# A change to a kernel

A Trainium2 kernel in raw Bass. Each change is traced through the code before it is run; then its result is given, and at the end why.

## The inputs

From the reference program:

~~~python
kernel_name = 'mk_vit_tower_cls_d1_tok_img768_r4_b27b77'
~~~

The reference program's inputs, by name, type and shape:

~~~text
x: float32 [64, 3, 224, 224]
cls_tok: float32 [1, 1, 192]
L0_tok_W_proj: float32 [192, 768]
L0_tok_b_proj: float32 [192]
L0_attn_wq: float32 [4, 192, 192]
L0_attn_wk: float32 [4, 192, 192]
L0_attn_wv: float32 [4, 192, 192]
L0_attn_wo: float32 [4, 192, 192]
L0_attn_w_gate: float32 [192, 768]
L0_attn_w_up: float32 [192, 768]
L0_ffn_gate_w: float32 [192, 4]
L0_ffn_gate_b: float32 [4]
L0_ffn_gate_center: float32 [4]
L0_ffn_w1: float32 [4, 192, 768]
L0_ffn_b1: float32 [4, 768]
L0_ffn_w2: float32 [4, 768, 192]
L0_ffn_b2: float32 [4, 192]
~~~

## The kernel

This version passes the check below. Parts that the changes do not touch are left out, as marked.

~~~python
from contextlib import ExitStack
import concourse.bass as bass
from concourse import mybir
F32 = mybir.dt.float32
F16 = mybir.dt.float16
ALU = mybir.AluOpType
ACT = mybir.ActivationFunctionType
AX_X = mybir.AxisListType.X
IMGS = 64
PAIR = 2
STEPS = IMGS // PAIR
TOK = 197
TP = PAIR * TOK
D = 192
KB = 96
DB = D // KB
PATCH = 768
PKT = PATCH // 128
E = 4
HD = 16
G = E * D // KB
HG = KB // HD
HU = HG // 2
HP = HG // 2
KS, QS = 3, 2
VW = 2 * HD + 1
WIN = 64
HID = 768
HM = HID // 128
ROWS = (128, TOK - 128)
QW = (0, 128)
KW0 = (0, TOK - 2 * 69)
KWN = (128, 138)
UNITS = G * 8
WSCALE = 256.0
INV = 1.0 / WSCALE
DVE_SHIFTS = (3,)
MASKED = 61440.0
MASK_ID = 16384.0
LN_EPS = 1e-5
def tile_of(tt):
    half, img = tt // 2, tt % 2
    return half, img, TOK * img + 128 * half, ROWS[half]
def unit_of(u):
    return u // 8, u // 4 % 2, u // 2 % 2, u % 2
def twos_of(g):
    return [(0, 3, 3 * (g // 3), g % 3)] if g < 6 else [(0, 2, 6, g - 6), (2, 1, g, 2)]
def vit_layer(nc, x_t, wp, tok_bias, wqkv, wo, wgu, gate_w, gate_bc, w1, b1, w2, b2, ident, mask_id,
              masks, out):
    with ExitStack() as ctx:
        def sb(name, shape, dt=F32):
            return ctx.enter_context(nc.sbuf_tensor(name, shape, dt))
        def sem(name):
            return ctx.enter_context(nc.semaphore(name))
# ... lines 55 to 65 left out
        ident_s = sb("ident_s", [128, 128])
        mask_id_s = sb("mask_id_s", [128, 128], F16)
        masks_s = sb("masks_s", [128, HU * sum(KWN)], F16)
        x_s = sb("x_s", [128, 2, PKT, TP], F16)
        h_next = sb("h_next", [128, 4, D])
        h = sb("h", [128, 4, D])
        z = sb("z", [128, 4, 256])
        zt1 = sb("zt1", [128, 3, TP], F16)
        zt2 = sb("zt2", [128, 3, TP], F16)
        stats = sb("stats", [128, 4, 6])
        mv = sb("mv", [128, 4, 2])
        veps = sb("veps", [128, 4])
        rstd = sb("rstd", [128, 4])
        power = sb("power", [128, 4])
        qt_f, kt_f = sb("qt_f", [128, 2 * G * TP], F16), sb("kt_f", [128, 2 * G * TP], F16)
        stacks_f = sb("stacks_f", [128, (KS * HG + QS * HP) * TP], F16)
        v_f = sb("v_f", [128, PAIR * 3 * E * 12 * VW], F16)
        qt = qt_f[0:KB].rearrange("p (g s t) -> p g s t", s=2, g=G)
        kt = kt_f[0:KB].rearrange("p (g s t) -> p g s t", s=2, g=G)
        ot = qt_f[:].rearrange("p (e c t) -> p e c t", e=E, c=4)
        kst = stacks_f[0:KB, 0:KS * HG * TP].rearrange("p (b h t) -> p b h t", b=KS, h=HG)
        qst = stacks_f[0:KB, KS * HG * TP:].rearrange("p (b h t) -> p b h t", b=QS, h=HP)
        v = v_f[:].rearrange("p (i n h c) -> p i n h c", i=PAIR, n=3, h=E * 12)
        XR, PR = 3, 4
        p_s = sb("p_s", [128, XR * HU * KWN[1]])
        sig = p_s[:, 0:4 * D].rearrange("p (t d) -> p t d", t=4)
        smin = sb("smin", [128, XR, HU])
        pt_f = sb("pt_f", [128, PR * 2 * HU * KWN[1]], F16)
        pt = pt_f[:].rearrange("p (r s n) -> p r s n", r=PR, s=2)
        gated = pt_f[:, 0:8 * D].bitcast(F32).rearrange("p (t d) -> p t d", t=4)
        o_raw = sb("o_raw", [128, 2, PAIR, HG, VW])
        o_rcp = sb("o_rcp", [128, 2, PAIR, HG, 1])
        o_e = sb("o_e", [128, 2, 4, 256])
        lg = sb("lg", [128, 4, E])
        top = sb("top", [128, 4, 1])
        onehot = sb("onehot", [128, 4, E])
        onehot_inv = sb("onehot_inv", [128, 4, E])
        oht = sb("oht", [E, TP], F16)
        GR = 3
        gel = sb("gel", [128, GR, TP])
        ht_f = sb("ht_f", [128, 2 * HM * TP], F16)
        ht = ht_f[:].rearrange("p (s m t) -> p s m t", s=2, m=HM)
        x_raw = ht_f[:].bitcast(F32).rearrange("p (k t) -> p k t", k=PKT)
        acc = sb("acc", [128, 4, D])
        bank = [ctx.enter_context(nc.psum_tensor(f"bank{n}", [128, 512], F32)) for n in range(8)]
# ... lines 111 to 116 left out
        merge_mm = sem("merge_mm")
        names = """patch_mm embedded z1_ready z2_ready z1t_mm z1t_hi z1t_lo z2t_mm z2t_hi z2t_lo var_ready rstd_ready
            proj_mm proj_hi proj_lo v_dup stacked0 stacked1 stacked2 scores_mm min_ready shifted p_ready pt_mm pt_hi pt_lo pv_mm
            o_copied o_summed o_rcp_ready o_twice o_ready ot_mm ot_hi ot_lo gu_mm sig_ready dve_own h_moved
            lg_mm onehot_ready oht_mm oht_ready b2_mm acc_ready hid_mm gel_ready ht_hi ht_lo ht_lo_dve ffn_mm
            x_hi x_lo""".split()
        S = {n: sem(n) for n in names}
# ... lines 124 to 126 left out
        stage_a = v_f[:].bitcast(F32)
        stage_b = stacks_f[:].bitcast(F32)
        merge_a = qt_f[0:KB].bitcast(F32)
        merge_b = kt_f[0:KB].bitcast(F32)
        wo_raw = merge_a[:, 0:DB * E * 256].rearrange("p (k e i) -> p k e i", k=DB, e=E)
        wgu_raw = merge_b[:, 0:G * 2 * D].rearrange("p (g n) -> p g n", g=G)
        def flat(t, part, rows):
            a = t[0:rows, part]
            n = len(a.shape)
            return a if n == 2 else a.rearrange({3: "p a b -> p (a b)", 4: "p a b c -> p (a b c)"}[n])
# ... lines 137 to 148 left out
        D_PASSES = ((0, 0, 0), (0, 0, 1), (1, 0, 0), (0, 1, 2), (1, 1, 2))
        def product(psum, passes):
            for n, (stat, mov) in enumerate(passes):
                mm = nc.tensor.matmul(psum, stat, mov, start=(n == 0), stop=(n == len(passes) - 1))
            return mm
        PATCH_BANK, PATCH_PARTS = 7, 3
        def patch_psum(tt):
            return bank[PATCH_BANK][0:tile_of(tt)[3], D * (tt % 2):D * (tt % 2) + D]
        def patch_part(pe, n):
            tt, part = divmod(n, PATCH_PARTS)
            _, _, c0, rows = tile_of(tt)
            if part == 0 and tt == 2:
                pe.wait_ge(S["embedded"], 1)
            passes = [(x_s[:, s, k, c0:c0 + rows], wp_s[:, m, k, :])
                      for k in range(PKT) for s, m in ((0, 0), (0, 1), (1, 0))]
            size = len(passes) // PATCH_PARTS
            for p in range(size * part, size * part + size):
                mm = nc.tensor.matmul(patch_psum(tt), *passes[p], start=(p == 0), stop=(p == len(passes) - 1))
            if part == PATCH_PARTS - 1:
                mm.then_inc(S["patch_mm"], 1)
        def turn(pe, z, ready, b0, done):
            for tt in range(4):
                _, _, c0, rows = tile_of(tt)
                if ready:
                    pe.wait_ge(S[ready], tt + 1)
                for blk in range(2):
                    mm = nc.tensor.transpose(bank[b0 + blk][:, c0:c0 + rows],
                                             z[0:rows, tt, 128 * blk:128 * blk + 128], ident_s[0:rows, 0:rows])
            mm.then_inc(S[done], 1)
        def high_of(act, b0, target, done, his):
            act.wait_ge(S[done], 1)
            for blk in range(2):
                nc.scalar.copy(target[:, 2 * blk, :], bank[b0 + blk][:, 0:TP]).then_inc(S[his], 1)
        def low_of(dve, b0, target, his, los):
            dve.wait_ge(S[his], 1)
            nc.vector.tensor_tensor(target[:, 1, :], bank[b0][:, 0:TP], target[:, 0, :],
                                    ALU.subtract).then_inc(S[los], 1)
            dve.wait_ge(S[his], 2)
            nc.vector.tensor_tensor(target[64:128, 2, :], bank[b0 + 1][64:128, 0:TP], target[64:128, 2, :],
                                    ALU.subtract).then_inc(S[los], 1)
        class Chain:
            def __init__(self, dve):
                self.dve, self.n = dve, 0
            def __call__(self, ins):
                self.n += 1
                ins.then_inc(S["dve_own"], 1)
                self.dve.wait_ge(S["dve_own"], self.n)
        def moments(chain, src, tt):
            half, img, _, rows = tile_of(tt)
            chain(nc.vector.bn_stats(stats[0:rows, tt, :], src[0:rows, tt, :]))
            chain(nc.vector.bn_aggr(mv[0:rows, tt, :], stats[0:rows, tt, :]))
            if img == 1:
                nc.vector.tensor_scalar(veps[0:rows, 2 * half:2 * half + 2], mv[0:rows, tt - 1:tt + 1, 1],
                                        LN_EPS, None, ALU.add).then_inc(S["var_ready"], 1)
        def inverse_std(pool, times):
            for half in range(2):
                t0, rows = 2 * half, ROWS[half]
                pool.wait_ge(S["var_ready"], 2 * times + half + 1)
                nc.gpsimd.tensor_tensor(rstd[0:rows, t0:t0 + 2], veps[0:rows, t0:t0 + 2],
                                        power[0:rows, t0:t0 + 2], ALU.pow).then_inc(S["rstd_ready"], 1)
        def normalise(dve, times, src, z, ready, tt):
            half, _, _, rows = tile_of(tt)
            dve.wait_ge(S["rstd_ready"], 2 * times + half + 1)
            for z0, z_n, s0 in ((0, D, 0), (D, 64, 128)):
                ins = nc.vector.tensor_scalar(z[0:rows, tt, z0:z0 + z_n], src[0:rows, tt, s0:s0 + z_n],
                                              mv[0:rows, tt, 0:1], rstd[0:rows, tt:tt + 1], ALU.subtract,
                                              ALU.mult)
            ins.then_inc(S[ready], 1)
        def add_token_bias(half):
            rows, t0 = ROWS[half], 2 * half
            return nc.vector.scalar_tensor_tensor(
                out=h_next[0:rows, t0:t0 + 2, :],
                in0=bank[PATCH_BANK][0:rows, 0:2 * D].rearrange("p (t d) -> p t d", t=2), scalar=INV,
                in1=tok_bias_s[0:rows, half:half + 1, :].broadcast_to([rows, 2, D]), op0=ALU.mult, op1=ALU.add)
        def logits():
            for tt in range(4):
                _, _, c0, rows = tile_of(tt)
                mm = product(bank[6][0:rows, E * tt:E * tt + E],
                             [(zt2[:, zi, c0:c0 + rows], gate_s[:, s, blk, :]) for s, blk, zi in D_PASSES])
            mm.then_inc(S["lg_mm"], 1)
# ... lines 229 to 255 left out
        def copy_onehot(dve):
            dve.wait_ge(S["oht_mm"], 1)
            nc.vector.tensor_copy(oht[:], bank[7][0:E, 0:TP]).then_inc(S["oht_ready"], 1)
        def bias2(pe):
            pe.wait_ge(S["oht_ready"], 1)
# ... lines 261 to 266 left out
        def add_bias2(dve):
            for half in range(2):
                rows, t0 = ROWS[half], 2 * half
                dve.wait_ge(S["b2_mm"], half + 1)
                nc.vector.tensor_tensor(acc[0:rows, t0:t0 + 2, :], h[0:rows, t0:t0 + 2, :],
                                        bank[6 + half][0:rows, 0:2 * D].rearrange("p (t d) -> p t d", t=2),
                                        ALU.add).then_inc(S["acc_ready"], 1)
        HID_BANK, OUT_BANK, EARLY = 6, 4, 2
        def hidden_mm(pe, a):
# ... lines 276 to 281 left out
        def expert_mm(pe, b):
            e, tt = b // 4, b % 4
            _, _, c0, rows = tile_of(tt)
            wait_low(pe, HM * e + HM - 1)
            wait_low(pe, HM * e + HM - 2)
            pe.wait_ge(S["acc_ready"], 2 + max(b - 1, 0))
            product(bank[OUT_BANK + b % 2][0:rows, 0:D], [(ht[:, s, m, c0:c0 + rows], w2_s[:, w, e, m, :])
                                                          for m in range(HM) for s, w in ((0, 0), (0, 1), (1, 0))]
                    ).then_inc(S["ffn_mm"], 1)
# ... lines 291 to 309 left out
        def hidden_high(eng, copy, a):
            e, m = divmod(a, HM)
            if m == 0 and e >= 1:
                eng.wait_ge(S["ffn_mm"], 4 * e)
            eng.wait_ge(S["gel_ready"], a + 1)
            copy(ht[:, 0, m, :], gel[:, a % GR, :]).then_inc(S["ht_hi"], 1)
        def experts_act(act):
            for a in range(HM * E):
                gelu(act, a)
                if a < HM:
                    hidden_high(act, nc.scalar.copy, a)
        def low_on_dve(a):
            return a >= HM and a % 2 == 1
        def wait_low(eng, a):
            done = S["ht_lo_dve" if low_on_dve(a) else "ht_lo"]
            eng.wait_ge(done, sum(low_on_dve(n) == low_on_dve(a) for n in range(a + 1)))
        def hidden_low(eng, tensor_tensor, a):
            eng.wait_ge(S["ht_hi"], a + 1)
            tensor_tensor(ht[:, 1, a % HM, :], gel[:, a % GR, :], ht[:, 0, a % HM, :], ALU.subtract
                          ).then_inc(S["ht_lo_dve" if low_on_dve(a) else "ht_lo"], 1)
        def experts_pool(pool, e):
            for a in range(HM * e, HM * e + HM):
                if not low_on_dve(a):
                    hidden_low(pool, nc.gpsimd.tensor_tensor, a)
# ... lines 334 to 341 left out
        def add_expert(dve, b):
            e, tt = b // 4, b % 4
            rows = tile_of(tt)[3]
            dve.wait_ge(S["ffn_mm"], b + 1)
            dve.wait_ge(S["acc_ready"], 2 + b)
            nc.vector.scalar_tensor_tensor(out=acc[0:rows, tt, :], in0=bank[OUT_BANK + b % 2][0:rows, 0:D],
                                           scalar=onehot_inv[0:rows, tt, e:e + 1], in1=acc[0:rows, tt, :],
                                           op0=ALU.mult, op1=ALU.add).then_inc(S["acc_ready"], 1)
        def store(sp, pair):
            for tt in range(4):
                half, img, _, rows = tile_of(tt)
                sp.wait_ge(S["acc_ready"], 2 + 4 * (E - 1) + tt + 1)
                sp.dma_start(out[pair, img, 128 * half:128 * half + rows, :],
                             acc[0:rows, tt, :]).then_inc(y_out, 16)
        with nc.Block() as block:
            @block.sync
            def _(sp):
                sp.dma_start(x_raw, x_t[0]).then_inc(x_in, 16)
                consts = [(ident_s, ident), (mask_id_s, mask_id), (masks_s, masks),
                          (tok_bias_s, tok_bias), (b1_s, b1)]
                sp.dma_start(gate_bc_s[:], gate_bc).then_inc(y_out, 16)
                sp.dma_start(wo_raw, wo).then_inc(const_in, 16)
                sp.dma_start(wgu_raw, wgu).then_inc(const_in, 16)
                for n, (stage, c0, cols, rows, src, _, _, free) in enumerate(splits):
                    if free:
                        sp.wait_ge(split_lo, free)
                    sp.dma_start(stage[0:rows, c0:c0 + cols], src).then_inc(stage_in, 16)
                    sp.wait_ge(stage_in, 16 * (n + 1))
                for dst, src in consts:
                    sp.dma_start(dst[:], src).then_inc(const_in, 16)
                sp.wait_ge(const_in, 16 * (2 + len(consts)))
            @block.scalar
            def _(act):
                for n, (stage, c0, cols, rows, _, target, scale, _) in enumerate(splits):
                    act.wait_ge(stage_in, 16 * (n + 1))
                    nc.scalar.activation(target(0), stage[0:rows, c0:c0 + cols], ACT.Copy,
                                         scale=scale).then_inc(split_hi, 1)
                for g in range(2 * E):
                    act.wait_ge(merge_mm, g + 1)
                    nc.scalar.activation(wgu_s[:, 0, g, :], bank[g][:, 0:2 * D], ACT.Copy,
                                         scale=WSCALE).then_inc(split_hi, 1)
                act.wait_ge(x_in, 16)
                nc.scalar.copy(x_s[:, 0], x_raw).then_inc(split_hi, 1)
            @block.vector
            def _(dve):
                for n, (stage, c0, cols, rows, _, target, scale, _) in enumerate(splits):
                    dve.wait_ge(split_hi, n + 1)
                    nc.vector.scalar_tensor_tensor(out=target(1), in0=stage[0:rows, c0:c0 + cols],
                                                   scalar=scale, in1=target(0), op0=ALU.mult,
                                                   op1=ALU.subtract).then_inc(split_lo, 1)
                for g in range(2 * E):
                    dve.wait_ge(split_hi, len(splits) + g + 1)
                    nc.vector.scalar_tensor_tensor(out=wgu_s[:, 1, g, :], in0=bank[g][:, 0:2 * D],
                                                   scalar=WSCALE, in1=wgu_s[:, 0, g, :], op0=ALU.mult,
                                                   op1=ALU.subtract).then_inc(split_lo, 1)
                dve.wait_ge(split_hi, len(splits) + 2 * E + 1)
                nc.vector.tensor_tensor(x_s[:, 1], x_raw, x_s[:, 0], ALU.subtract).then_inc(split_lo, 1)
                dve.wait_ge(split_lo, 4)
                nc.vector.memset(v[:, :, :, :, 2 * HD:VW], 1.0)
                nc.vector.memset(power[:], -0.5)
                for e in range(E):
                    nc.vector.memset(rank_s[:, e:e + 1], float(E - e))
            @block.tensor
            def _(pe):
                pe.wait_ge(const_in, 16 * 2)
                for g in range(2 * E):
                    e, i0 = g // 2, g % 2 * 128
                    for k in range(DB):
                        mm = nc.tensor.matmul(bank[g][:, 0:2 * D], wo_raw[:, k, e, i0:i0 + 128],
                                              wgu_raw[:, e * DB + k, :], start=(k == 0), stop=(k == DB - 1))
                    mm.then_inc(merge_mm, 1)
        with nc.Block() as block:
            @block.sync
            def _(sp):
                sp.dma_start(x_raw, x_t[1]).then_inc(x_in, 16)
            @block.tensor
            def _(pe):
                for n in range(4 * PATCH_PARTS):
                    patch_part(pe, n)
                turn(pe, z, "z1_ready", 4, "z1t_mm")
            @block.scalar
            def _(act):
                high_of(act, 4, zt1, "z1t_mm", "z1t_hi")
            @block.gpsimd
            def _(pool):
                inverse_std(pool, 0)
            @block.vector
            def _(dve):
                nc.vector.memset(kst, 0.0)
                chain = Chain(dve)
                for half in range(2):
                    dve.wait_ge(S["patch_mm"], 2 * half + 2)
                    add_token_bias(half).then_inc(S["embedded"], 1)
                    dve.wait_ge(S["embedded"], half + 1)
                    for img in range(PAIR):
                        moments(chain, h_next, 2 * half + img)
                for tt in range(4):
                    normalise(dve, 0, h_next, z, "z1_ready", tt)
                low_of(dve, 4, zt1, "z1t_hi", "z1t_lo")
                dve.wait_ge(S["z1t_mm"], 1)
                nc.vector.memset(z[:], 0.0)
                nc.vector.memset(h[:], 0.0)
# ... lines 444 to 448 left out
        def last_use(b):
            return max(n for n in range(len(proj)) if n % PB == b) + 1
        def proj_psum(n):
            kind, j = proj[n]
            if kind == "v":
                return bank[n % PB][0:ROWS[j // 4], 0:2 * D]
            return bank[n % PB][0:KB, 0:TP]
        def proj_target(n, part):
            kind, j = proj[n]
            if kind == "v":
                half, img, _, rows = tile_of(j // 2)
                return v[0:rows, img, 2 * half, 24 * (j % 2):24 * (j % 2) + 24, part * HD:part * HD + HD]
            return (kt if kind == "k" else qt)[:, j, part, :]
        def proj_src(n):
            p = proj_psum(n)
            return p.rearrange("p (h d) -> p h d", d=HD) if proj[n][0] == "v" else p
        def proj_scale(n):
            return -INV * HD ** -0.5 if proj[n][0] == "q" else INV
        def stacks_done(g):
            return sum(16 * 9 * len(twos_of(n)) for n in range(g % 3, g + 1, 3))
        def queries_left(e):
            return [g for g in range(2 * e + 2, G)
                    if any(j0 <= j < j0 + n for _, n, j0, _ in twos_of(g) for j in (2 * e, 2 * e + 1))]
        SR, TR = 3, 3
        T_BANK, O_BANK, OT_BANK = 3, 6, 7
        GU_BANKS = [u % SR for u in range(UNITS - SR, UNITS)] + [T_BANK]
        def o_bank(rows):
            return bank[O_BANK][0:rows, 0:PAIR * HG * VW].rearrange("p (i h c) -> p i h c", i=PAIR, h=HG)
        def p_slot(u):
            c0 = u % XR * HU * KWN[1]
            return p_s[0:ROWS[unit_of(u)[1]], c0:c0 + HU * KWN[unit_of(u)[1]]]
        def split_heads(ap):
            return ap.rearrange("p (h k) -> p h k", h=HU)
        def shift_on_dve(u):
            return u % 4 in DVE_SHIFTS
        LAG_T, LAG_PV = 2, 4
        LAG_OC, LAG_OR = 5, 6
        OT_STEP = 24
        OT_GAP = 2
        PATCH_STEP, PATCH_GAP = OT_STEP + OT_GAP + 1, 1
        PIPE = 16 * (E - 1) + OT_STEP + OT_GAP + 1
        def window_at(s, lag):
            u = s - lag
            return u // 4 if 0 <= u < UNITS and u % 4 == 3 else None
        def patch_at(s):
            n, half = s - PATCH_STEP, 2 * PATCH_PARTS
            if 0 <= n < half:
                return n
            return n - PATCH_GAP if half <= n - PATCH_GAP < 2 * half else None
        def turned_at(s):
            e, left = divmod(s - OT_STEP, 16)
            return (e, left // OT_GAP) if 0 <= e < E and left in (0, OT_GAP) else None
        with nc.Fori(0, STEPS) as i:
            with nc.Block(no_gpsimd_drain=True) as block:
                @block.sync
                def _(sp):
                    def stack(g):
                        sp.wait_ge(S["proj_lo"], len(proj) if g >= 3 else 2 * 3)
                        if g >= QS:
                            sp.wait_ge(S["scores_mm"], 8 * (g - QS + 1))
                        done = S[f"stacked{g % 3}"]
                        for two, n, j0, p in twos_of(g):
                            js = slice(j0, j0 + n)
                            for b in range(3):
                                q_part, k_part = ((0, 0), (0, 1), (1, 0))[b]
                                sp.dma_start(qst[32 * b:32 * b + 32, g % QS, two:two + n],
                                             qt[32 * p:32 * p + 32, js, q_part]).then_inc(done, 16)
                                for a in range(2):
                                    r0, k0, h0 = 32 * b + HD * a, 32 * p + HD * a, 2 * two + a
                                    sp.dma_start(kst[r0:r0 + HD, g % KS, h0:h0 + 2 * n - 1:2],
                                                 kt[k0:k0 + HD, js, k_part]).then_inc(done, 16)
                    stack(0)
                    for img in range(PAIR):
                        sp.wait_ge(S["proj_lo"], v_first + 2 * img + 2)
                        sp.dma_start(v[0:69, img, 1], v[KW0[1]:128, img, 0]).then_inc(S["v_dup"], 16)
                    for g in range(1, G):
                        stack(g)
                    sp.wait_ge(S["ffn_mm"], 4 * E)
                    sp.dma_start(x_raw, x_t[(i + 2) % STEPS]).then_inc(x_in, 16)
                    store(sp, (i + (STEPS - 1)) % STEPS)
                @block.tensor
                def _(pe):
                    turn(pe, z, None, 6, "z2t_mm")
                    for n, (kind, j) in enumerate(proj):
                        if n == AT_LOGITS:
# ... lines 534 to 541 left out
                        if kind == "v":
                            _, _, c0, rows = tile_of(j // 2)
                            w0 = 2 * D * (j % 2)
                            passes = [(zt1[:, zi, c0:c0 + rows], wqkv_s[:, s, 2, blk, w0:w0 + 2 * D])
                                      for s, blk, zi in D_PASSES]
                        else:
                            m = 0 if kind == "q" else 1
                            passes = [(wqkv_s[:, s, m, blk, KB * j:KB * j + KB], zt1[:, zi, :])
                                      for s, blk, zi in D_PASSES]
                        product(proj_psum(n), passes).then_inc(S["proj_mm"], 1)
                    def scores(u):
                        g, half, hh, img = unit_of(u)
                        q0, rows = TOK * img + QW[half], ROWS[half]
                        k0, kn = TOK * img + KW0[half], KWN[half]
                        if u % 8 == 0:
                            pe.wait_ge(S[f"stacked{g % 3}"], stacks_done(g))
                        if u >= SR:
                            pe.wait_ge(S["p_ready"], u - SR + 1)
                        else:
                            pe.wait_ge(S["proj_lo"], last_use(u))
                        ps = bank[u % SR][0:rows, 0:HU * kn]
                        m0 = half * HU * KWN[0]
                        nc.tensor.matmul(ps, mask_id_s[0:rows, 0:rows], masks_s[0:rows, m0:m0 + HU * kn],
                                         start=True, stop=False)
                        for two, j0, j1 in ((0, 0, 2), (1, 2, 3)) if hh == 0 else ((1, 0, 1), (2, 1, 3)):
                            h0 = HU * hh
                            mm = nc.tensor.matmul(ps[:, j0 * kn:j1 * kn], qst[:, g % QS, two, q0:q0 + rows],
                                                  kst[:, g % KS, h0 + j0:h0 + j1, k0:k0 + kn],
                                                  start=False, stop=(j1 == HU))
                        mm.then_inc(S["scores_mm"], 1)
                    def turn_p(u):
                        _, half, _, _ = unit_of(u)
                        rows, kn, nk = ROWS[half], KWN[half], (128, 69)[half]
                        pe.wait_ge(S["p_ready"], u + 1)
                        if u >= TR:
                            pe.wait_ge(S["pt_lo"], u - TR + 1)
                        else:
                            pe.wait_ge(S["proj_lo"], last_use(T_BANK + u))
                        for b in range(HU * kn // nk):
                            mm = nc.tensor.transpose(bank[T_BANK + u % TR][0:nk, b * nk:b * nk + rows],
                                                     p_slot(u)[:, b * nk:b * nk + nk],
                                                     ident_s[0:rows, 0:rows])
                        mm.then_inc(S["pt_mm"], 1)
                    def times_v(u):
                        g, half, hh, img = unit_of(u)
                        w = u // 4
                        rows, nk = ROWS[half], (128, 69)[half]
                        pe.wait_ge(S["pt_lo"], u + 1)
                        if u == 0:
                            pe.wait_ge(S["acc_ready"], 2)
                        if u == 4:
                            pe.wait_ge(S["v_dup"], 32)
                        if u % 4 == 0 and w >= 1:
                            pe.wait_ge(S["o_copied"], w)
                        for j in range(HU):
                            head = HG * g + HU * hh + j
                            passes = []
                            for b in range(1 + half):
                                c = ((1 + half) * j + b) * nk
                                passes += [(pt[0:nk, u % PR, s, c:c + rows], v[0:nk, img, half + b, head, :])
                                           for s in range(2)]
                            mm = product(o_bank(rows)[:, img, HU * hh + j, :], passes)
                        mm.then_inc(S["pv_mm"], 1)
                    def turn_o(e, blk):
                        pe.wait_ge(S["o_ready"], 4 * e + 4)
                        if 2 * e + blk > 0:
                            pe.wait_ge(S["ot_lo"], 2 * e + blk)
                        if e == 1:
                            pe.wait_ge(S["embedded"], 2)
                        for tt in range(4):
                            _, _, c0, rows = tile_of(tt)
                            mm = nc.tensor.transpose(bank[OT_BANK][:, c0:c0 + rows],
                                                     o_e[0:rows, e % 2, tt, 128 * blk:128 * blk + 128],
                                                     ident_s[0:rows, 0:rows])
                        mm.then_inc(S["ot_mm"], 1)
                    def gate_up(tt, experts):
                        _, _, c0, rows = tile_of(tt)
                        passes = [(ot[:, e, zi, c0:c0 + rows], wgu_s[:, s, 2 * e + blk, :])
                                  for e in range(E) for s, blk, zi in D_PASSES]
                        for n in range(len(D_PASSES) * experts[0], len(D_PASSES) * (experts[-1] + 1)):
                            mm = nc.tensor.matmul(bank[GU_BANKS[tt]][0:rows, 0:2 * D], *passes[n],
                                                  start=(n == 0), stop=(n == len(passes) - 1))
                        return mm
                    for s in range(PIPE):
                        if s < UNITS:
                            scores(s)
                        n = patch_at(s)
                        if n is not None:
                            if n == 0:
                                pe.wait_ge(S["x_lo"], 1)
                                pe.wait_ge(S["ot_lo"], 2)
                            patch_part(pe, n)
                        tt = s - UNITS
                        if 0 <= tt < 4:
                            if tt == 0:
                                pe.wait_ge(S["ot_lo"], 2 * (E - 1))
                            if tt < SR:
                                pe.wait_ge(S["p_ready"], UNITS - SR + tt + 1)
                            else:
                                pe.wait_ge(S["pt_lo"], UNITS)
                            gate_up(tt, range(0, E - 1))
                        if 0 <= s - LAG_T < UNITS:
                            turn_p(s - LAG_T)
                        if 0 <= s - LAG_PV < UNITS:
                            times_v(s - LAG_PV)
                        if turned_at(s):
                            turn_o(*turned_at(s))
                    turn(pe, z, "z1_ready", T_BANK + 1, "z1t_mm")
                    pe.wait_ge(S["ot_lo"], 2 * E)
                    for tt in range(4):
                        gate_up(tt, range(E - 1, E)).then_inc(S["gu_mm"], 1)
                    pe.wait_ge(S["z1t_lo"], 2)
                    experts_pe(pe)
                @block.scalar
                def _(act):
                    high_of(act, 6, zt2, "z2t_mm", "z2t_hi")
                    for n in range(len(proj)):
                        act.wait_ge(S["proj_mm"], n + 1)
                        nc.scalar.activation(proj_target(n, 0), proj_src(n), ACT.Copy,
                                             scale=proj_scale(n)).then_inc(S["proj_hi"], 1)
                        if n == PB:
                            act.wait_ge(x_in, 16 * i + 32)
                            nc.scalar.copy(x_s[:, 0], x_raw).then_inc(S["x_hi"], 1)
                    for s in range(PIPE):
                        w = window_at(s, LAG_OC)
                        if w is not None:
                            rows = ROWS[w % 2]
                            act.wait_ge(S["pv_mm"], 4 * w + 4)
                            if w >= 2:
                                act.wait_ge(S["o_ready"], w - 1)
                            nc.scalar.copy(o_raw[0:rows, w % 2], o_bank(rows)).then_inc(S["o_copied"], 1)
                        u = s - LAG_T
                        if 0 <= u < UNITS:
                            half = unit_of(u)[1]
                            nk, n = (128, 69)[half], HU * KWN[half]
                            act.wait_ge(S["pt_mm"], u + 1)
                            if u >= PR:
                                act.wait_ge(S["pv_mm"], u - PR + 1)
                            nc.scalar.copy(pt[0:nk, u % PR, 0, 0:n], bank[T_BANK + u % TR][0:nk, 0:n]
                                           ).then_inc(S["pt_hi"], 1)
                        if s < UNITS:
                            half = unit_of(s)[1]
                            rows, kn = ROWS[half], KWN[half]
                            if shift_on_dve(s):
                                act.wait_ge(S["shifted"], 1 + sum(shift_on_dve(j) for j in range(s)))
                                ins = nc.scalar.activation(p_slot(s), p_slot(s), ACT.Exp, scale=-1.0)
                            else:
                                act.wait_ge(S["min_ready"], s + 1)
                                if s >= XR:
                                    act.wait_ge(S["pt_mm"], s - XR + 1)
                                for j in range(HU):
                                    ins = nc.scalar.activation(
                                        p_slot(s)[:, j * kn:j * kn + kn], bank[s % SR][0:rows, j * kn:j * kn + kn],
                                        ACT.Exp, scale=-1.0, bias=smin[0:rows, s % XR, j:j + 1])
                            ins.then_inc(S["p_ready"], 1)
                        if turned_at(s):
                            e, blk = turned_at(s)
                            for g in queries_left(e):
                                act.wait_ge(S[f"stacked{g % 3}"], stacks_done(g))
                            act.wait_ge(S["ot_mm"], 2 * e + blk + 1)
                            nc.scalar.copy(ot[:, e, 2 * blk, :], bank[OT_BANK][:, 0:TP]
                                           ).then_inc(S["ot_hi"], 1)
                    high_of(act, T_BANK + 1, zt1, "z1t_mm", "z1t_hi")
                    for tt in range(4):
                        rows = tile_of(tt)[3]
                        act.wait_ge(S["gu_mm"], tt + 1)
                        nc.scalar.activation(sig[0:rows, tt, :], bank[GU_BANKS[tt]][0:rows, 0:D], ACT.Exp,
                                             scale=-INV).then_inc(S["sig_ready"], 1)
                    experts_act(act)
                @block.gpsimd
                def _(pool):
                    def divide(w):
                        half, g = w % 2, w // 2
                        e, gp, rows = g // 2, g % 2, ROWS[half]
                        o = o_e[0:rows, e % 2, 2 * half:2 * half + 2]
                        mine = o[:, :, KB * gp:KB * gp + KB].rearrange("p t (h d) -> p t h d", d=HD)
                        pool.wait_ge(S["o_copied"], w + 1)
                        if e >= 2 and gp == 0:
                            pool.wait_ge(S["ot_mm"], 2 * (e - 1))
                        nc.gpsimd.tensor_tensor(mine, o_raw[0:rows, w % 2, :, :, 0:HD],
                                                o_raw[0:rows, w % 2, :, :, HD:2 * HD],
                                                ALU.add).then_inc(S["o_summed"], 1)
                        pool.wait_ge(S["o_summed"], w + 1)
                        pool.wait_ge(S["o_rcp_ready"], w + 1)
                        rcp = o_rcp[0:rows, w % 2]
                        if gp == 1:
                            twice = o[:, :, D:256].rearrange("p t (h d) -> p t h d", d=HD)
                            nc.gpsimd.tensor_tensor(twice, mine[:, :, 2:HG], rcp[:, :, 2:HG].broadcast_to(
                                [rows, PAIR, HG - 2, HD]), ALU.mult).then_inc(S["o_twice"], 1)
                            pool.wait_ge(S["o_twice"], 2 * e + half + 1)
                        nc.gpsimd.tensor_tensor(mine, mine, rcp.broadcast_to([rows, PAIR, HG, HD]),
                                                ALU.mult).then_inc(S["o_ready"], 1)
                    pool.wait_ge(S["x_hi"], 1)
                    nc.gpsimd.tensor_tensor(x_s[:, 1], x_raw, x_s[:, 0], ALU.subtract).then_inc(S["x_lo"], 1)
                    pool.wait_ge(S["acc_ready"], 2)
                    nc.gpsimd.tensor_copy(h[:, 0:2], h_next[:, 0:2])
                    nc.gpsimd.tensor_copy(h[0:ROWS[1], 2:4], h_next[0:ROWS[1], 2:4]).then_inc(S["h_moved"], 1)
                    for w in range(2 * G - 2):
                        divide(w)
                    inverse_std(pool, 0)
                    divide(2 * G - 2)
                    divide(2 * G - 1)
                    experts_pool(pool, 0)
                    inverse_std(pool, 1)
                    for e in range(1, E):
                        experts_pool(pool, e)
                @block.vector
                def _(dve):
                    chain = Chain(dve)
                    low_of(dve, 6, zt2, "z2t_hi", "z2t_lo")
                    for n in range(len(proj)):
                        dve.wait_ge(S["proj_hi"], n + 1)
# ... lines 754 to 764 left out
                    for s in range(PIPE):
                        if s < UNITS:
                            half = unit_of(s)[1]
                            rows, kn = ROWS[half], KWN[half]
                            ps = split_heads(bank[s % SR][0:rows, 0:HU * kn])
                            least = smin[0:rows, s % XR, :]
                            dve.wait_ge(S["scores_mm"], s + 1)
                            nc.vector.tensor_reduce(least, ps, AX_X, ALU.min).then_inc(S["min_ready"], 1)
                            if shift_on_dve(s):
                                dve.wait_ge(S["min_ready"], s + 1)
                                if s >= XR:
                                    dve.wait_ge(S["pt_mm"], s - XR + 1)
                                nc.vector.tensor_tensor(split_heads(p_slot(s)), ps,
                                                        least.unsqueeze(2).broadcast_to([rows, HU, kn]),
                                                        ALU.subtract).then_inc(S["shifted"], 1)
                        u = s - LAG_T
                        if 0 <= u < UNITS:
                            half = unit_of(u)[1]
                            nk, n = (128, 69)[half], HU * KWN[half]
                            dve.wait_ge(S["pt_hi"], u + 1)
                            nc.vector.tensor_tensor(pt[0:nk, u % PR, 1, 0:n], bank[T_BANK + u % TR][0:nk, 0:n],
                                                    pt[0:nk, u % PR, 0, 0:n], ALU.subtract
                                                    ).then_inc(S["pt_lo"], 1)
                        w = window_at(s, LAG_OR)
                        if w is not None:
                            rows = ROWS[w % 2]
                            dve.wait_ge(S["o_copied"], w + 1)
                            if w >= 2:
                                dve.wait_ge(S["o_ready"], w - 1)
                            nc.vector.reciprocal(o_rcp[0:rows, w % 2], o_raw[0:rows, w % 2, :, :, 2 * HD:VW]
                                                 ).then_inc(S["o_rcp_ready"], 1)
                        n = patch_at(s - 1)
                        if n is not None and (n + 1) % (2 * PATCH_PARTS) == 0:
                            half = n // (2 * PATCH_PARTS)
                            if half == 0:
                                dve.wait_ge(S["h_moved"], 1)
                            dve.wait_ge(S["patch_mm"], 2 * half + 2)
                            add_token_bias(half).then_inc(S["embedded"], 1)
                        if s == UNITS:
                            dve.wait_ge(S["embedded"], 2)
                            for tt in range(4):
                                moments(chain, h_next, tt)
                        if s == UNITS + 2:
                            for tt in range(4):
                                normalise(dve, 0, h_next, z, "z1_ready", tt)
                        if turned_at(s):
                            e, blk = turned_at(s)
                            r0, third = ((0, 1), (64, 2))[blk]
                            dve.wait_ge(S["ot_hi"], 2 * e + blk + 1)
                            nc.vector.tensor_tensor(ot[r0:128, e, third, :], bank[OT_BANK][r0:128, 0:TP],
                                                    ot[r0:128, e, 2 * blk, :], ALU.subtract
                                                    ).then_inc(S["ot_lo"], 1)
                    low_of(dve, T_BANK + 1, zt1, "z1t_hi", "z1t_lo")
                    for tt in range(4):
                        rows = tile_of(tt)[3]
                        sg, gu, gu_psum = sig[0:rows, tt, :], gated[0:rows, tt, :], bank[GU_BANKS[tt]]
                        dve.wait_ge(S["sig_ready"], tt + 1)
                        chain(nc.vector.tensor_scalar(sg, sg, 1.0, None, ALU.add))
                        chain(nc.vector.reciprocal(sg, sg))
                        chain(nc.vector.scalar_tensor_tensor(out=gu, in0=gu_psum[0:rows, 0:D], scalar=INV,
                                                             in1=sg, op0=ALU.mult, op1=ALU.mult))
                        chain(nc.vector.scalar_tensor_tensor(out=gu, in0=gu_psum[0:rows, D:2 * D],
                                                             scalar=INV, in1=gu, op0=ALU.mult, op1=ALU.mult))
                        chain(nc.vector.tensor_tensor(h[0:rows, tt, :], h[0:rows, tt, :], gu, ALU.add))
                        moments(chain, h, tt)
# ... lines 830 to 835 left out
        with nc.Block() as block:
            @block.sync
            def _(sp):
                store(sp, STEPS - 1)
                sp.wait_ge(y_out, 64 * STEPS + 80)
            @block.tensor
            def _(pe):
                turn(pe, z, None, 6, "z2t_mm")
                pe.wait_ge(S["z2t_lo"], 2)
                logits()
                turn_onehot(pe)
                bias2(pe)
                pe.wait_ge(S["acc_ready"], 2)
                experts_pe(pe)
            @block.scalar
            def _(act):
                high_of(act, 6, zt2, "z2t_mm", "z2t_hi")
                experts_act(act)
            @block.gpsimd
            def _(pool):
                for e in range(E):
                    experts_pool(pool, e)
            @block.vector
            def _(dve):
                low_of(dve, 6, zt2, "z2t_hi", "z2t_lo")
                choose(dve, Chain(dve))
                copy_onehot(dve)
                dve.wait_ge(y_out, 64 * STEPS + 16)
                add_bias2(dve)
                for e in range(E):
                    experts_dve(dve, e)
def layouts(x, cls_tok, L0_tok_W_proj, L0_tok_b_proj, L0_attn_wq, L0_attn_wk, L0_attn_wv, L0_attn_wo,
# ... lines 868 to 871 left out
    def rows(a, kb):
        return a.reshape(-1, kb, *a.shape[1:]).swapaxes(0, 1)
    def packed(a):
        return np.stack([a[0:128], np.concatenate([a[128:D], a[128:D]])], 1)
# ... lines 876 to 883 left out
    gate_bc[:, 1] = L0_ffn_gate_center
    order = np.empty((G, HP), int)
    for g in range(G):
        for two, n, j0, row in twos_of(g):
            order[j0:j0 + n, row] = HP * g + two + np.arange(n)
    columns = (2 * HD * order.reshape(-1, 1) + np.arange(2 * HD)).reshape(-1)
    wq, wk, wv = (w.transpose(2, 0, 1).reshape(D, E * D) for w in (L0_attn_wq, L0_attn_wk, L0_attn_wv))
# ... lines 891 to 893 left out
    for half in range(2):
# ... lines 895 to 897 left out
        masks.append(np.tile(m, (1, HU)))
# ... lines 899 to 916 left out
def kernel(**inputs):
# ... lines 918 to 922 left out
    args = {n: nc.dram_tensor(f"{n}_dram", a.shape, mybir.dt.from_np(a.dtype), kind="ExternalInput").ap()
            for n, a in arrays.items()}
    out = nc.dram_tensor("out_dram", (STEPS, PAIR, TOK, D), F32, kind="ExternalOutput").ap()
# ... lines 926 to 929 left out
~~~

## The check

Each version is built for the chip and then run in the instruction-level simulator with its race detector on. The run must end, and the outputs must be finite and agree with the reference within bounds. A version can fail by a data race, a semaphore race, a deadlock, NaN or inf, wrong values, a read of memory that it has not written, or a refusal by the build. The simulator fills memory that was never written with NaN and refuses most reads of bytes that still belong to an earlier tile.

## Change 1, to the kernel above

~~~diff
--- before.py
+++ after.py
@@ -83,8 +83,8 @@
         qt = qt_f[0:KB].rearrange("p (g s t) -> p g s t", s=2, g=G)
         kt = kt_f[0:KB].rearrange("p (g s t) -> p g s t", s=2, g=G)
         ot = qt_f[:].rearrange("p (e c t) -> p e c t", e=E, c=4)
-        kst = stacks_f[0:KB, 0:KS * HG * TP].rearrange("p (b h t) -> p b h t", b=KS, h=HG)
-        qst = stacks_f[0:KB, KS * HG * TP:].rearrange("p (b h t) -> p b h t", b=QS, h=HP)
+        kst = stacks_f[:, 0:KS * HG * TP].rearrange("p (b h t) -> p b h t", b=KS, h=HG)
+        qst = stacks_f[:, KS * HG * TP:].rearrange("p (b h t) -> p b h t", b=QS, h=HP)
         v = v_f[:].rearrange("p (i n h c) -> p i n h c", i=PAIR, n=3, h=E * 12)
         XR, PR = 3, 4
         p_s = sb("p_s", [128, XR * HU * KWN[1]])
@@ -427,7 +427,7 @@
                 inverse_std(pool, 0)
             @block.vector
             def _(dve):
-                nc.vector.memset(kst, 0.0)
+                nc.vector.memset(stacks_f[:], 0.0)
                 chain = Chain(dve)
                 for half in range(2):
                     dve.wait_ge(S["patch_mm"], 2 * half + 2)
@@ -470,8 +470,8 @@
             return [g for g in range(2 * e + 2, G)
                     if any(j0 <= j < j0 + n for _, n, j0, _ in twos_of(g) for j in (2 * e, 2 * e + 1))]
         SR, TR = 3, 3
-        T_BANK, O_BANK, OT_BANK = 3, 6, 7
-        GU_BANKS = [u % SR for u in range(UNITS - SR, UNITS)] + [T_BANK]
+        T_BANK, O_BANK, OT_BANK = SR, SR + TR, 7
+        GU_BANKS = [u % SR for u in range(UNITS - SR, UNITS)] + [T_BANK] * (SR == 3)
         def o_bank(rows):
             return bank[O_BANK][0:rows, 0:PAIR * HG * VW].rearrange("p (i h c) -> p i h c", i=PAIR, h=HG)
         def p_slot(u):
@@ -481,12 +481,13 @@
             return ap.rearrange("p (h k) -> p h k", h=HU)
         def shift_on_dve(u):
             return u % 4 in DVE_SHIFTS
-        LAG_T, LAG_PV = 2, 4
-        LAG_OC, LAG_OR = 5, 6
-        OT_STEP = 24
-        OT_GAP = 2
-        PATCH_STEP, PATCH_GAP = OT_STEP + OT_GAP + 1, 1
-        PIPE = 16 * (E - 1) + OT_STEP + OT_GAP + 1
+        LAG_T, LAG_HI, LAG_LO, LAG_PV = 2, 3, 4, 5
+        LAG_OC, LAG_OR = 6, 7
+        OT_STEP, OT_GAP, OT_HI, OT_LO = 25, 3, 1, 2
+        PATCH_STEP, PATCH_GAP, PATCH_LAG = 6, 2, 2
+        GU_STEPS = {64: 0, 66: 1, 69: 2, 70: 3}
+        LN_STEPS = (66, 68)
+        PIPE = 16 * (E - 1) + OT_STEP + OT_GAP + OT_LO + 1
         def window_at(s, lag):
             u = s - lag
             return u // 4 if 0 <= u < UNITS and u % 4 == 3 else None
@@ -561,7 +562,7 @@
                             pe.wait_ge(S["proj_lo"], last_use(u))
                         ps = bank[u % SR][0:rows, 0:HU * kn]
                         m0 = half * HU * KWN[0]
-                        nc.tensor.matmul(ps, mask_id_s[0:rows, 0:rows], masks_s[0:rows, m0:m0 + HU * kn],
+                        nc.tensor.matmul(ps, mask_id_s[:, 0:rows], masks_s[:, m0:m0 + HU * kn],
                                          start=True, stop=False)
                         for two, j0, j1 in ((0, 0, 2), (1, 2, 3)) if hh == 0 else ((1, 0, 1), (2, 1, 3)):
                             h0 = HU * hh
@@ -606,7 +607,7 @@
                         pe.wait_ge(S["o_ready"], 4 * e + 4)
                         if 2 * e + blk > 0:
                             pe.wait_ge(S["ot_lo"], 2 * e + blk)
-                        if e == 1:
+                        if e == 0:
                             pe.wait_ge(S["embedded"], 2)
                         for tt in range(4):
                             _, _, c0, rows = tile_of(tt)
@@ -629,10 +630,16 @@
                         if n is not None:
                             if n == 0:
                                 pe.wait_ge(S["x_lo"], 1)
-                                pe.wait_ge(S["ot_lo"], 2)
+                                pe.wait_ge(S["acc_ready"], 2)
                             patch_part(pe, n)
-                        tt = s - UNITS
-                        if 0 <= tt < 4:
+                        if 0 <= s - LAG_T < UNITS:
+                            turn_p(s - LAG_T)
+                        if 0 <= s - LAG_PV < UNITS:
+                            times_v(s - LAG_PV)
+                        if turned_at(s):
+                            turn_o(*turned_at(s))
+                        tt = GU_STEPS.get(s)
+                        if tt is not None:
                             if tt == 0:
                                 pe.wait_ge(S["ot_lo"], 2 * (E - 1))
                             if tt < SR:
@@ -640,13 +647,7 @@
                             else:
                                 pe.wait_ge(S["pt_lo"], UNITS)
                             gate_up(tt, range(0, E - 1))
-                        if 0 <= s - LAG_T < UNITS:
-                            turn_p(s - LAG_T)
-                        if 0 <= s - LAG_PV < UNITS:
-                            times_v(s - LAG_PV)
-                        if turned_at(s):
-                            turn_o(*turned_at(s))
-                    turn(pe, z, "z1_ready", T_BANK + 1, "z1t_mm")
+                    turn(pe, z, "z1_ready", OUT_BANK, "z1t_mm")
                     pe.wait_ge(S["ot_lo"], 2 * E)
                     for tt in range(4):
                         gate_up(tt, range(E - 1, E)).then_inc(S["gu_mm"], 1)
@@ -670,7 +671,7 @@
                             if w >= 2:
                                 act.wait_ge(S["o_ready"], w - 1)
                             nc.scalar.copy(o_raw[0:rows, w % 2], o_bank(rows)).then_inc(S["o_copied"], 1)
-                        u = s - LAG_T
+                        u = s - LAG_HI
                         if 0 <= u < UNITS:
                             half = unit_of(u)[1]
                             nk, n = (128, 69)[half], HU * KWN[half]
@@ -694,14 +695,14 @@
                                         p_slot(s)[:, j * kn:j * kn + kn], bank[s % SR][0:rows, j * kn:j * kn + kn],
                                         ACT.Exp, scale=-1.0, bias=smin[0:rows, s % XR, j:j + 1])
                             ins.then_inc(S["p_ready"], 1)
-                        if turned_at(s):
-                            e, blk = turned_at(s)
+                        if turned_at(s - OT_HI):
+                            e, blk = turned_at(s - OT_HI)
                             for g in queries_left(e):
                                 act.wait_ge(S[f"stacked{g % 3}"], stacks_done(g))
                             act.wait_ge(S["ot_mm"], 2 * e + blk + 1)
                             nc.scalar.copy(ot[:, e, 2 * blk, :], bank[OT_BANK][:, 0:TP]
                                            ).then_inc(S["ot_hi"], 1)
-                    high_of(act, T_BANK + 1, zt1, "z1t_mm", "z1t_hi")
+                    high_of(act, OUT_BANK, zt1, "z1t_mm", "z1t_hi")
                     for tt in range(4):
                         rows = tile_of(tt)[3]
                         act.wait_ge(S["gu_mm"], tt + 1)
@@ -777,7 +778,7 @@
                                 nc.vector.tensor_tensor(split_heads(p_slot(s)), ps,
                                                         least.unsqueeze(2).broadcast_to([rows, HU, kn]),
                                                         ALU.subtract).then_inc(S["shifted"], 1)
-                        u = s - LAG_T
+                        u = s - LAG_LO
                         if 0 <= u < UNITS:
                             half = unit_of(u)[1]
                             nk, n = (128, 69)[half], HU * KWN[half]
@@ -793,28 +794,28 @@
                                 dve.wait_ge(S["o_ready"], w - 1)
                             nc.vector.reciprocal(o_rcp[0:rows, w % 2], o_raw[0:rows, w % 2, :, :, 2 * HD:VW]
                                                  ).then_inc(S["o_rcp_ready"], 1)
-                        n = patch_at(s - 1)
+                        n = patch_at(s - PATCH_LAG)
                         if n is not None and (n + 1) % (2 * PATCH_PARTS) == 0:
                             half = n // (2 * PATCH_PARTS)
                             if half == 0:
                                 dve.wait_ge(S["h_moved"], 1)
                             dve.wait_ge(S["patch_mm"], 2 * half + 2)
                             add_token_bias(half).then_inc(S["embedded"], 1)
-                        if s == UNITS:
+                        if s == LN_STEPS[0]:
                             dve.wait_ge(S["embedded"], 2)
                             for tt in range(4):
                                 moments(chain, h_next, tt)
-                        if s == UNITS + 2:
+                        if s == LN_STEPS[1]:
                             for tt in range(4):
                                 normalise(dve, 0, h_next, z, "z1_ready", tt)
-                        if turned_at(s):
-                            e, blk = turned_at(s)
+                        if turned_at(s - OT_LO):
+                            e, blk = turned_at(s - OT_LO)
                             r0, third = ((0, 1), (64, 2))[blk]
                             dve.wait_ge(S["ot_hi"], 2 * e + blk + 1)
                             nc.vector.tensor_tensor(ot[r0:128, e, third, :], bank[OT_BANK][r0:128, 0:TP],
                                                     ot[r0:128, e, 2 * blk, :], ALU.subtract
                                                     ).then_inc(S["ot_lo"], 1)
-                    low_of(dve, T_BANK + 1, zt1, "z1t_hi", "z1t_lo")
+                    low_of(dve, OUT_BANK, zt1, "z1t_hi", "z1t_lo")
                     for tt in range(4):
                         rows = tile_of(tt)[3]
                         sg, gu, gu_psum = sig[0:rows, tt, :], gated[0:rows, tt, :], bank[GU_BANKS[tt]]
~~~

### Trace

1. The hunks, in the diff's order.
 - `kst`, `qst`: views over 128 partitions of `stacks_f` instead of 96.
 - Memset: `stacks_f[:]` instead of `kst`.
 - `T_BANK = SR` = 3, `O_BANK = SR + TR` = 6, `GU_BANKS` = [1, 2, 0, 3]: same values as before.
 - New lags: transpose 2, high copy 3, low 4, PV 5, `o_raw` copy 6, reciprocal 7. `OT_STEP, OT_GAP` = 25, 3 with `OT_HI, OT_LO` = 1, 2. Patch at 6 with gap 2 and lag 2. `GU_STEPS`, `LN_STEPS`. `PIPE` = 48+25+3+2+1 = 79.
 - Mask matmul: 128 contraction rows always.
 - `turn_o`: the `embedded` wait moves from e=1 to e=0.
 - PE: the patch waits `acc_ready` 2 instead of `ot_lo` 2; gate/up comes after the transposes, at listed steps.
 - `OUT_BANK` (4) replaces `T_BANK + 1` (4).
 - ACT and DVE: indices follow the new lags.

2. Wider operands. Is any row 96..127 unwritten? `nc.vector.memset(stacks_f[:], 0.0)` covers 128 × (18+6)·394 elements, in the second block, after the first block used the bytes as `stage_b`. The loop's DMAs write rows 32b..32b+31, b<3, so rows 96..127 stay zero in both operands and add 0. Both operands start at partition 0 with 128 rows, which is legal. `qst` rows 0..95 get all three `two` slots per group.

3. Mask matmul, half 1: `mask_id_s[:, 0:69]` by `masks_s[:, ...]`. `dst[:]` is loaded with all 128 rows under `const_in`, so every byte is written. Rows 69..127 contribute nothing if `mask_id` is diagonal, as its name and `MASK_ID` suggest. The host lines that fill both arrays are left out, so this stays a small uncertainty.

4. PSUM rings. PE `turn_p(u)` at s=u+2 waits `pt_lo` u-2, that is, unit u-3. The low of unit u-3 now runs on DVE at s=u+1, one step earlier. The high copy on ACT at s=u+3 waits `pt_mm` u+1 and, for u≥4, `pv_mm` u-3; `times_v(u-4)` is at PE s=u+1. The low waits `pt_hi` u+1 and `times_v(u)` waits `pt_lo` u+1. For u=0 these are PE 2, ACT 3, DVE 4, PE 5; for u=63, 65, 66, 67, 68. The T banks and the `pt` slots stay guarded by counts, whatever the lag.

5. Can the wider lags deadlock? ACT at s needs `scores(s)`, `turn_p(s-3)` at PE s-1 and `pv_mm` from PE s-2. PE `scores(s)` needs `p_ready` s-2 from ACT s-3. PE `times_v(4w)` at s=4w+5 needs `o_copied` w, issued by ACT at s=4(w-1)+3+6=4w+5, before that step's exp; that copy needs `pv_mm` 4w from PE 4w+4. All prerequisites lie earlier, so no cycle arises.

6. Score-side slots. `scores(s)` waits for unit s-3's exp, so DVE may overwrite `smin[s%3]` after `scores_mm` s+1. Writers of `p_slot(s)` wait `pt_mm` s-2, on ACT and on DVE alike. These hold.

7. Windows. DVE's reciprocal of w is at 4w+10, after ACT's copy at 4w+9. ACT's overwrite of `o_raw[w%2]` waits `o_ready` w-1, thus `divide(w-2)`, whose reciprocal was at 4w+2. For w=15: copy at 69, reciprocal at 70. `divide(12)` needs `ot_mm` 4, from PE s=44. This closes.

8. Patch, now before the first `turn_o`. `patch_at` gives n=0..5 at s=6..11 and n=6..11 at s=14..19; nothing at 12, 13. DVE, two steps late, sees n=5 at s=13 and n=11 at s=21. Does bank 7 still hold live bias data at s=6? `pe.wait_ge(S["acc_ready"], 2)` follows both `add_bias2` reads, the second of bank 7. The one-hot copy from bank 7 increments `oht_ready`, on which `bias2` waits. For n=6 the PE waits `embedded` 1, set at DVE 13, so the bank is not written under the read.

9. `h_next` is overwritten earlier, at DVE s=13. The pool's copies finish under `h_moved`, awaited there. They depend on `x_lo` and `acc_ready` 2, before any `divide`, so no loop through later pool work. Patch operands `x_s` are complete under `x_lo`.

10. `turn_o` steps: 25, 28; 41, 44; 57, 60; 73, 76. ACT follows at +1 and DVE at +2, the last at 78 < 79. Bank 7 passes from patch to `turn_o(0, 0)` under `embedded` 2 (DVE 21). Each later `turn_o` waits the previous `ot_lo`: for s=28 it is DVE 27. `o_ready` 4 depends on DVE 22, before 25. `turned_at` returns a tuple or None, so (0, 0) is truthy.

11. `ot` lies over `qt`. Columns of e hold j=2e, 2e+1. For e=0 the only left reader is g=2, for e=1 g=4, 5, for e=2 and 3 none; ACT waits those `stacked` counts. Earlier groups' stacks were awaited by the PE, whose outputs precede this copy. `stack(5)` needs `scores_mm` 32, well before s=42.

12. Gate/up. Step 64: bank 1, `p_ready` 62, `ot_lo` 6 (DVE s=62). Step 66: bank 2, `p_ready` 63. Step 69: bank 0, `p_ready` 64. Step 70: bank 3, `pt_lo` 64 (DVE 67). `p_ready` of a unit follows its minimum too, so DVE reads are over. Each bank holds one open group until the last expert, and no other matmul touches banks 0..3 between.

13. Layer norm. Moments at DVE 66 follow `embedded` 2. Normalise at 68 waits `rstd_ready`, which the pool gives after `divide(13)`, whose reciprocal is at DVE 62. `divide(15)` comes later and needs DVE 70, after 68; no cycle. The tail `turn` writes banks 4, 5; PE already met `pt_lo` 64. `gated` lies over `pt` slots 0, 1 and `sig` over `p_s`; both are written after `gu_mm`, behind all of the PE's reads, and the Trainium skill states that matmuls complete in program order.

14. Experts reuse banks 6, 7: the PE met `o_ready` 16 at s=73 and `ot_lo` 8 before them. `experts_pe`, `hidden_mm` and the loop's resets are partly left out; the diff leaves them alone.

15. Forecast: no fault was found. The riskiest new access is the early patch write into bank 7, closed by `pe.wait_ge(S["acc_ready"], 2)` before it and by `embedded` 2 at e=0 after it. The version is expected to pass.

Verdict before the run: it passes the check (chance of passing: 92 in 100).

### Result

The version passed the check.

## Why change 1 passed

A near version deadlocked:

~~~text
DeadlockException: Deadlock detected!
simulate(): machine quiescent with 34 timeline(s) still parked — deadlock:
  core 0 I-1597: parked on SemWait { wait: SyncWait { sync_type: semaphore, id: 108, ant_name: Some("embedded"), wait_mode: sem_ge_imm, wait_value: Some(2), wait_reg: None }, receive_overhead_ns: 29 }
  core 0 I-3136: parked on SemWait { wait: SyncWait { sync_type: semaphore, id: 127, ant_name: Some("min_ready"), wait_mode: sem_ge_imm, wait_value: Some(43), wait_reg: None }, receive_overhead_ns: 4 }
[cut]
~~~

From that version to this one:

~~~diff
--- before.py
+++ after.py
@@ -485,6 +485,5 @@
         LAG_OC, LAG_OR = 6, 7
         OT_STEP, OT_GAP, OT_HI, OT_LO = 25, 3, 1, 2
-        PATCH_STEP, PATCH_GAP = OT_STEP + OT_GAP + OT_LO, 2
-        PATCH_LAG = 2
+        PATCH_STEP, PATCH_GAP, PATCH_LAG = 6, 2, 2
         GU_STEPS = {64: 0, 66: 1, 69: 2, 70: 3}
         LN_STEPS = (66, 68)
@@ -609,5 +608,5 @@
                         if 2 * e + blk > 0:
                             pe.wait_ge(S["ot_lo"], 2 * e + blk)
-                        if e == 1:
+                        if e == 0:
                             pe.wait_ge(S["embedded"], 2)
                         for tt in range(4):
@@ -632,5 +631,5 @@
                             if n == 0:
                                 pe.wait_ge(S["x_lo"], 1)
-                                pe.wait_ge(S["ot_lo"], 2)
+                                pe.wait_ge(S["acc_ready"], 2)
                             patch_part(pe, n)
                         if 0 <= s - LAG_T < UNITS:
~~~

The easiest place to break is bank 7, shared by the patch product and `turn_o`. With `PATCH_STEP, PATCH_GAP, PATCH_LAG = 6, 2, 2` the PE issues patch parts 0..5 at s=6..11 and 6..11 at s=14..19. DVE issues its two `add_token_bias` at s=13 and s=21. The first `turn_o` comes at s=25, so its `embedded` 2 depends only on earlier PE work, and the wait under `if e == 0:` keeps it from overwriting patch sums not yet read. `pe.wait_ge(S["acc_ready"], 2)` guards the bank before part 0; the old `ot_lo` 2 would there have waited on a `turn_o` still to come.

In the near version `PATCH_STEP` was 25+3+2 = 30: parts 0..5 at s=30..35, parts 6..11 at s=38..43. `turn_o(1, 0)` at s=41 waited for `embedded` 2, which needs `patch_mm` 4 from part 11 at s=43 on the same in-order queue. The message fits: `embedded` with `wait_value: Some(2)` is likely the PE. `min_ready` 43 is likely ACT's exp of s=42, whose `scores(42)` sits behind the parked PE. The rule comes from the code: a queue cannot wait for a product of its own later instruction.

On a chip. No chip run of this version is shown, and a pass in the simulator leaves that open.

The trace in hindsight. The forecast was right. Steps 8 and 10 decided it: patch parts end at PE s=19, `embedded` 2 comes at DVE s=21, and the first `turn_o` is at s=25, guarded by that count. Step 9 closes the pool side through `h_moved`. Recounting the lags, windows, gate/up banks and `queries_left` gives the same values.



Step 3 rested on left-out host lines for `mask_id` and `masks`; step 14 rested partly on left-out `experts_pe`, `hidden_mm` and the resets. The pass settles both for the checker only.

To carry over. When work sharing a PSUM bank is moved in a step-pipelined kernel, tabulate the step of each part on every engine and check that no wait on the in-order PE queue needs a part which that queue issues later. Then check that the bank's handover wait stands before the first new user, here `embedded` 2 at e == 0.
